# A change to a kernel

A Trainium2 kernel in raw Bass. Each change is traced through the code before it is run; then its result is given, and at the end why.

## The kernel

This version passes the check below. Parts that the changes do not touch are left out, as marked.

~~~python
from contextlib import ExitStack
import concourse.bass as bass
from concourse import mybir
P = 128
F32, F16 = mybir.dt.float32, mybir.dt.float16
I32, U32 = mybir.dt.int32, mybir.dt.uint32
ALU = mybir.AluOpType
ACT = mybir.ActivationFunctionType
AX = mybir.AxisListType
ENG = mybir.EngineType
ds = bass.ds
W_SCALE = 64.0
# ... lines 13 to 16 left out
def wait_from_first(eng, sem, value):
    if not (isinstance(value, int) and value <= 0):
        eng.wait_ge(sem, value)
def build(nc, a, out):
    N, D = a["x"].shape
    E = a["src"].shape[0]
    R = a["L0_gnn_W"].shape[0]
    NX = a["L0_ffn_Wr"].shape[1]
    H = a["L0_ffn_W1"].shape[2]
    NT = ceil_div(N, P)
    LAST = N - (NT - 1) * P
    ET = ceil_div(E, P)
    EC = ceil_div(ET, P)
    KC = D // P
    HC = H // P
    UNROLL = 8
    PAIRS = ET + NT - 1
    PW = ceil_div(PAIRS, UNROLL) * UNROLL
    DUMMY = NT
# ... lines 36 to 42 stand in the diff
        def sem(name):
            return whole.enter_context(nc.semaphore(name))
        def sb(name, shape, dt, ctx=whole):
            return ctx.enter_context(nc.sbuf_tensor(name, shape, dt))
# ... lines 47 to 51 left out
        ones = sb("ones", [P, P], F32)
# ... lines 53 to 60 left out
        consts_ready, steps = sem("consts_ready"), sem("dve_steps")
        done_steps = [0]
        def link(dve, ins):
            done_steps[0] += 1
            ins.then_inc(steps, 1)
            dve.wait_ge(steps, done_steps[0])
        def inverse_of_root(dve, result, root, value):
            link(dve, nc.vector.reciprocal(result[:], root[:]))
            link(dve, nc.vector.tensor_tensor(result[:], result[:], value[:], ALU.mult))
            link(dve, nc.vector.tensor_tensor(root[:], root[:], result[:], ALU.add))
            link(dve, nc.vector.tensor_scalar(root[:], root[:], 0.5, None, ALU.mult))
# ... lines 72 to 78 stand in the diff
            RD = (R + 1) * D
            X_GROUPS = ((0, 2), (2, 6), (6, 14), (14, NT))
            MID = 2047.0
            assert N <= 4096 and PAIRS < 2048
# ... lines 83 to 94 left out
            ystage = sb("ystage", [P, 2, R, D], F32, s2)
# ... lines 96 to 99 left out
            rstd = [sb(f"rstd{g}", [P, b - f], F32, s2) for g, (f, b) in enumerate(X_GROUPS)]
            shift = [sb(f"shift1{g}", [P, b - f], F32, s2) for g, (f, b) in enumerate(X_GROUPS)]
# ... lines 102 to 108 stand in the diff
            before_end = sb("before_end", [P, EC, PW], F16, s2)
            iota_pair = sb("iota_pair", [P, PW], F32, s2)
            tile_no = sb("tile_no", [P, EC], F32, s2)
            iota_rel = sb("iota_rel", [P, R], F32, s2)
            first_i, last_i, last_s = (sb(n, [P, EC], I32, s2) for n in ("first_i", "last_i", "last_s"))
            last_m, first, last, span, totals, carry, begin, end, is_last, beyond, begin_v, end_v, offset = (
                sb(n, [P, EC], F32, s2) for n in (
# ... lines 116 to 125 left out
            edge_diag = sb("edge_diag", [P, 2, P], F32, s2)
# ... lines 127 to 133 left out
            p_edge = ps("p_edge", s2)
# ... lines 135 to 144 left out
            par_turned, par_kept = sem("par_turned"), sem("par_kept")
            spans_ready, prefix_made, prefix_kept = sem("spans_ready"), sem("prefix_made"), sem("prefix_kept")
# ... lines 147 to 152 stand in the diff
            run_cnt_ready, counts_stored, counts_loaded = sem("run_cnt_ready"), sem("counts_stored"), sem("counts_loaded")
# ... lines 154 to 160 stand in the diff
                        return g, t - f
            def piece(q):
                return slice(q * 512, min((q + 1) * 512, RD))
            with nc.Block() as block:
                @block.sync
                def _(sp):
                    def load_x(g):
# ... lines 168 to 171 left out
                        if b == NT:
                            sp.dma_start(xs[0:LAST, NT - 1, :], x[(NT - 1) * P:N, :]).then_inc(x_loaded[g], 16)
                    def load_runs():
                        for t, i in ((run_dst_i, dst), (run_typ_i, typ)):
                            sp.dma_start(t[0:FULL_L, :], i[0:FULL_L * ET].rearrange("(p e) -> p e", e=ET)).then_inc(runs_loaded, 16)
                            sp.dma_start(t[FULL_L:FULL_L + 1, 0:TAIL_L], i[FULL_L * ET:E].rearrange("(p e) -> p e", p=1)
                                         ).then_inc(runs_loaded, 16)
                    def bounce_counts():
                        sp.wait_ge(run_cnt_ready, 1)
                        sp.dma_start(counts.rearrange("(p e) -> p e", e=ET), run_cnt[:]).then_inc(counts_stored, 16)
# ... lines 182 to 214 left out
                        if t == 20:
                            bounce_counts()
# ... lines 217 to 223 stand in the diff
                @block.gpsimd
                def _(pool):
                    imp = dict(allow_small_or_imprecise_dtypes=True)
# ... lines 227 to 232 stand in the diff
                    pool.memset(src_i[:, EC - 1, :], 0).then_inc(pads_set, 1)
                    pool.memset(typ_i[:, EC - 1, :], 0).then_inc(pads_set, 1)
                    pool.memset(cnt_f[:, EC - 1, :], 0.0).then_inc(pads_set, 1)
                    pool.memset(run_dst_i[:], -1).then_inc(pads_set, 1)
                    pool.memset(run_typ_i[:], 0).then_inc(pads_set, 1)
                    pool.iota(iota_row[:], [[1, P]], base=0, channel_multiplier=0, **imp).then_inc(consts_ready, 1)
                    pool.iota(iota_col[:], [[P, NT]], base=0, channel_multiplier=1, **imp).then_inc(consts_ready, 1)
                    pool.iota(iota_pair[:], [[1, PW]], base=0, channel_multiplier=0, **imp).then_inc(consts_ready, 1)
                    pool.iota(iota_rel[:], [[1, R]], base=0, channel_multiplier=0, **imp).then_inc(consts_ready, 1)
                    pool.iota(tile_no[:], [[P, EC]], base=0, channel_multiplier=1, **imp).then_inc(consts_ready, 1)
                    pool.affine_select(out=lower[:], in_=ones[:], compare_op=ALU.is_gt, fill=0.0,
                                       base=0, pattern=[[1, P]], channel_multiplier=-1).then_inc(consts_ready, 1)
                    pool.affine_select(out=upper[:], in_=ones[:], compare_op=ALU.is_gt, fill=0.0,
                                       base=0, pattern=[[-1, P]], channel_multiplier=1).then_inc(consts_ready, 1)
                @block.tensor
                def _(pe):
                    nr = raw.shape[0]
                    def turn(t):
                        pe.wait_ge(xn_made, t + 1)
                        for c in range(KC):
                            mm = pe.transpose(p_turn[t % 2][:, c * P:(c + 1) * P], xs[:, t, c * P:(c + 1) * P], ident[:])
                        mm.then_inc(turned, 1)
                    def product(t, q):
# ... lines 256 to 264 left out
                        for n, (xp, wp, c) in enumerate(terms):
                            mm = pe.matmul(o, xt[:, t % 2, xp, c * P:(c + 1) * P], wp[:, c, piece(q)],
                                           start=(n == 0), stop=(n == len(terms) - 1))
                        mm.then_inc(y_made if q < NY else root_made, 1)
                    def pair_columns(parts, made):
                        for k, values in enumerate(parts):
                            for c in range(EC):
# ... lines 272 to 278 stand in the diff
                        for q in range(NY + 1):
# ... lines 280 to 289 stand in the diff
                            pair_columns((off_h,), off_made)
                        if t == 10:
                            pe.wait_ge(blk_kept, 1)
# ... lines 293 to 306 stand in the diff
                                      ).then_inc(carried_made, 1)
                        if t == 18:
                            pe.wait_ge(carried_kept, 1)
                            pe.wait_ge(params_loaded, 48)
                            pe.transpose(p_edge[:, 0:nr], raw[:], ident[0:nr, 0:nr]).then_inc(par_turned, 1)
# ... lines 312 to 316 left out
                def _(act):
# ... lines 318 to 365 left out
                def _(dve):
# ... lines 367 to 414 left out
                    def find_begins():
# ... lines 416 to 420 left out
                        ins = V.tensor_tensor(begin[:], p_edge[:, 0:EC], carry[:], ALU.add)
                        ins.then_inc(prefix_kept, 1)
                        dve.wait_ge(prefix_kept, 1)
                        V.tensor_tensor(begin_v[:], begin[:], beyond[:], ALU.add)
                        V.tensor_tensor(offset[:], first[:], begin[:], ALU.subtract)
                        link(dve, V.tensor_tensor(end[:], begin[:], span[:], ALU.add))
# ... lines 427 to 432 stand in the diff
                        link(dve, ins)
                        for c in range(EC):
                            V.scalar_tensor_tensor(pair_hot[:, c, :], iota_pair[:], begin_v[:, c:c + 1],
                                                   before_end[:, c, :], ALU.is_ge, ALU.mult).then_inc(hot_ready, 1)
                    def keep_blocks():
                        dve.wait_ge(off_made, 1)
                        V.tensor_tensor(blk_raw[:], p_edge[:, 0:PW], iota_pair[:], ALU.add).then_inc(blk_kept, 1)
# ... lines 440 to 442 left out
                    def keep_dst():
                        dve.wait_ge(dst_made, 1)
                        link(dve, V.tensor_scalar(rel_from[:], blk_f[:], -float(P), MID, ALU.mult, ALU.add))
# ... lines 446 to 452 stand in the diff
                        V.memset(same[:, ET:ET + 1], 0.0)
                        V.tensor_copy(run_typ[:], run_typ_i[:])
                        link(dve, V.tensor_copy(run_dst[:], run_dst_i[:]))
                        V.tensor_tensor(same[:, 1:ET], run_dst[:, 1:ET], run_dst[:, 0:ET - 1], ALU.is_equal)
                        V.tensor_scalar(at_first[:], run_dst[:], run_dst[:, 0:1], None, ALU.is_equal)
                        V.tensor_scalar(at_last[:], run_dst[:], run_dst[:, ET - 1:ET], None, ALU.is_equal)
                        V.tensor_scalar(edge_diag[:, 0, :], ident[:], run_dst[:, 0:1], None, ALU.mult)
                        link(dve, V.tensor_scalar(edge_diag[:, 1, :], ident[:], run_dst[:, ET - 1:ET], None, ALU.mult))
                        V.engine_nop().then_inc(diag_ready, 1)
                    def type_hots():
                        link(dve, V.tensor_tensor(type_hot[:], run_typ[:].unsqueeze(1).to_broadcast([P, R, ET]),
                                                  iota_rel[:].unsqueeze(2).to_broadcast([P, R, ET]), ALU.is_equal))
# ... lines 465 to 477 left out
                    def carry_masks():
                        dve.wait_ge(ends_made, 1)
                        V.scalar_tensor_tensor(from_left[:], p_edge[:, 0:P], run_dst[:, ET - 1:ET], lower[:], ALU.is_equal, ALU.mult)
                        link(dve, V.scalar_tensor_tensor(from_right[:], p_edge[:, P:2 * P], run_dst[:, 0:1], upper[:],
                                                         ALU.is_equal, ALU.mult))
                        V.engine_nop().then_inc(masks_ready, 1)
                    def keep_carried():
                        dve.wait_ge(carried_made, 1)
                        V.tensor_copy(carried[:].rearrange("p a r -> p (a r)"), p_edge[:, 0:2 * R]).then_inc(carried_kept, 1)
# ... lines 487 to 505 left out
                    def keep_params():
                        dve.wait_ge(par_turned, 1)
                        V.tensor_copy(params[:], p_edge[:, 0:params.shape[1]]).then_inc(par_kept, 1)
                    V.memset(acc[:, NT, :], 0.0)
                    statistics(0)
                    shifts(0)
                    turned_lo(0)
# ... lines 513 to 519 stand in the diff
                        wait_from_first(dve, y_stored[t % 2], 32 * (t // 2))
                        evict(t, 2)
# ... lines 522 to 527 left out
                            find_spans()
                        if t == 2:
# ... lines 530 to 544 stand in the diff
                            count_ahead(range(0, 2))
                        if t == 9:
# ... lines 547 to 550 left out
                        if t == 11:
                            keep_dst()
                            count_ahead(range(7, R))
                            count_behind(range(0, 1))
# ... lines 555 to 561 stand in the diff
                            ends_counts()
                        if t == 16:
# ... lines 564 to 578 left out
        w1h = sb("w1h", [P, KC * NX, H], F16)
        w1l = sb("w1l", [P, KC * NX, H], F16)
        w2 = sb("w2", [P, 2 * NX, HC // 2, 2, D], F16)
        TG = 5
        NG = NT // TG
# ... lines 584 to 593 stand in the diff
            PIECES = 4 * KC * NX
# ... lines 595 to 607 stand in the diff
            def w_part(n, part):
                i, half = n // 2 % (KC * NX), n % 2
                if n < PIECES // 2:
# ... lines 611 to 653 stand in the diff
                    V = nc.vector
                    def weigh(p):
                        wait_from_first(dve, summed, p - HOTS + 1)
                        V.tensor_scalar(hot_w[:, p % HOTS, :], iota_row[:], dst_rel[:, p:p + 1], weight[:, p:p + 1],
                                        ALU.is_equal, ALU.mult).then_inc(hots_weighed, 1)
                    def blocks_of(p):
                        return nc.values_load_multi_w_load_instructions(
                            blk[0:1, p:p + UNROLL], engines=(ENG.DVE,), min_val=0, max_val=DUMMY,
                            skip_runtime_bounds_check_because="clamped to DUMMY on chip")[1]
                    def add(p, no):
                        dve.wait_ge(summed, p + 1)
                        wait_from_first(dve, added, p)
                        here = acc[:, ds(no, 1), :].rearrange("p a d -> p (a d)")
                        V.tensor_tensor(here, p_sum[p % SUMS][:, 0:D], here, ALU.add).then_inc(added, 1)
                    def weight_lo(n):
                        dve.wait_ge(w_hi, n + 1)
                        V.scalar_tensor_tensor(w_part(n, 1), staged(n), W_SCALE, w_part(n, 0),
                                               ALU.mult, ALU.subtract).then_inc(w_lo, 1)
                    for p in range(AHEAD):
                        weigh(p)
                    for p in range(PAIRS):
                        if p % UNROLL == 0:
                            nos = blocks_of(p)
                        add(p, nos[p % UNROLL])
                        if p + AHEAD < PAIRS:
                            weigh(p + AHEAD)
                        n, off = divmod(p - LO_FROM, LO_EVERY)
                        if off == 0 and 0 <= n < PIECES:
                            weight_lo(n)
# ... lines 683 to 685 left out
        tile_expert = sb("tile_expert", [P, ST], I32)
        b2_loaded = sem("b2_loaded")
# ... lines 688 to 693 stand in the diff
            var_eps, std, rstd = (arr(n, [2, 2, TG]) for n in ("var_eps4", "std4", "rstd4"))
            shift, stretch = arr("shift", [2, TG]), arr("stretch", [NT])
            iota_e, iota_slot, trash = arr("iota_e", [NX]), arr("iota_slot", [ST]), arr("trash", [1])
# ... lines 697 to 705 stand in the diff
            rounded, tiles_f, end_e, begin_e = (arr(n, [NX]) for n in ("rounded", "tiles_f", "end_e", "begin_e"))
            where = arr("where", [2, NT])
            scaled, slot_no, slot_tile, slot_row = (arr(n, [2, NT]) for n in ("scaled", "slot_no", "slot_tile", "slot_row"))
            expert_f, expert_c = arr("expert_f", [ST]), arr("expert_c", [ST])
            x_in_f = x_in[:].rearrange("p b t d -> p (b t d)")
            HALF_N = float(N // 2)
# ... lines 712 to 723 left out
            x1_ready, x1_stored = sem("x1_ready"), sem("x1_stored")
# ... lines 725 to 728 left out
            gate_ready, gate_stored = sem("gate_ready"), sem("gate_stored")
# ... lines 730 to 732 left out
            with nc.Block() as block:
                @block.sync
                def _(sp):
                    def load(g):
                        par = g % 2
                        if g == NG - 1:
                            sp.dma_start(x_in[:, par, 0:TG - 1, :], row_group(g * TG, TG - 1, x)).then_inc(x_in_loaded[par], 16)
# ... lines 740 to 749 stand in the diff
                            sp.wait_ge(xn_ready, TG * g)
                            sp.dma_start(row_group((g - 1) * TG, TG, xn_table)[:, :, 0:D], xn[:, (g - 1) % 2, :, :]
# ... lines 752 to 758 stand in the diff
                    sp.wait_ge(gate_stored, 16)
                @block.gpsimd
                def _(pool):
                    imp = dict(allow_small_or_imprecise_dtypes=True)
                    pool.iota(iota_e[:], [[1, NX]], base=0, channel_multiplier=0, **imp).then_inc(iotas_ready, 1)
                    pool.iota(iota_slot[:], [[1, ST]], base=0, channel_multiplier=0, **imp).then_inc(iotas_ready, 1)
                    pool.iota(trash[:], [[0, 1]], base=N + 1, channel_multiplier=1, **imp).then_inc(iotas_ready, 1)
                    pool.memset(ones_h[:], 1.0).then_inc(iotas_ready, 1)
                    pool.affine_select(out=later_h[:], in_=ones[:], compare_op=ALU.is_ge, fill=0.0,
                                       base=0, pattern=[[-1, P]], channel_multiplier=1).then_inc(iotas_ready, 1)
                @block.scalar
                def _(act):
# ... lines 771 to 803 left out
                def _(pe):
                    def turn(n):
                        pe.wait_ge(xn_ready, n + 1)
                        wait_from_first(pe, kept, n - 1)
                        for c in range(KC):
                            mm = pe.transpose(p_turn[n % 2][:, c * P:(c + 1) * P],
                                              xn[:, n // TG % 2, n % TG, c * P:(c + 1) * P], ident[:])
                        mm.then_inc(turned, 1)
                    pe.wait_ge(rows_loaded, 32)
                    turn(0)
                    for n in range(NT):
# ... lines 815 to 818 left out
                        for c in range(KC):
                            mm = pe.matmul(p_logit[bank][:, at * NX:(at + 1) * NX], xn_t[:, n % 4, c * P:(c + 1) * P],
                                           wr[:, c, :], start=(c == 0), stop=(c == KC - 1))
                        mm.then_inc(tile_logit, 1)
# ... lines 823 to 827 left out
                    for u in range(2 * NG):
                        pe.wait_ge(token_hots, u + 1)
                        pe.wait_ge(row_hots, u + 1)
                        for t in range(TG):
                            mm = pe.matmul(p_slot[:, 0:2 * ST], row_hot[:, u % 2, t, :],
                                           slot_hot[:, u % 2, t, :, :].rearrange("p a s -> p (a s)"),
                                           start=(u + t == 0), stop=(u == 2 * NG - 1 and t == TG - 1))
                        mm.then_inc(hots_used, 1)
                @block.vector
                def _(dve):
                    V = nc.vector
# ... lines 839 to 846 stand in the diff
                            ins = V.bn_stats(stats[:, t, :], acc[:, g * TG + t, :])
                        link(dve, ins)
                        for t in range(TG):
# ... lines 850 to 854 left out
                    def roots(g):
                        h = g % 2
                        dve.wait_ge(root_ready, g + 1)
                        if g > 1:
                            dve.wait_ge(xn_ready, TG * (g - 1))
# ... lines 860 to 930 left out
                    for u in range(2 * NG):
                        k, tiles = u % 2, slice(u // 2 * TG, (u // 2 + 1) * TG)
                        wait_from_first(dve, hots_used, u - 1)
                        V.tensor_tensor(slot_hot[:, k, :, 0, :], iota_slot[:].unsqueeze(1).to_broadcast([P, TG, ST]),
                                        slot_tile[:, k, tiles].unsqueeze(2).to_broadcast([P, TG, ST]),
                                        ALU.is_equal).then_inc(tile_hots, 1)
                        V.tensor_tensor(row_hot[:, k, :, :], iota_row[:].unsqueeze(1).to_broadcast([P, TG, P]),
                                        slot_row[:, k, tiles].unsqueeze(2).to_broadcast([P, TG, P]), ALU.is_equal
                                        ).then_inc(row_hots, 1)
                        if u == 0:
                            dve.wait_ge(ratio_ready, 1)
# ... lines 942 to 951 stand in the diff
                    link(dve, V.tensor_scalar(expert_c[:], expert_f[:], float(NX - 1), None, ALU.min))
                    V.tensor_copy(tile_expert[:], expert_c[:])
                    dve.wait_ge(hots_used, 2 * NG)
# ... lines 955 to 959 left out
        with ExitStack() as s5:
# ... lines 961 to 981 left out
            rows_in = [sem("slot_rows_in0"), sem("slot_rows_in1")]
# ... lines 983 to 989 left out
            def experts_of(engine, lo, n):
                return nc.values_load_multi_w_load_instructions(
                    tile_expert[0:1, ds(lo, n)], engines=(engine,), min_val=0, max_val=NX - 1,
                    skip_runtime_bounds_check_because="clamped on chip")[1]
# ... lines 994 to 999 left out
            with nc.Block() as block:
                @block.sync
                def _(sp):
                    sp.dma_start(b2_rows[:], a["L0_ffn_b2"].partition_broadcast(P)).then_inc(b2_loaded, 16)
                @block.gpsimd
                def _(pool):
                    def gather(s, half, par):
                        if exists(s):
                            pool.wait_ge(read_set, s + 1)
                            wait_from_first(pool, turned, s - 1)
                            wait_from_first(pool, gate_kept, s - 1)
                            pool.sem_inc(issue_clear)
                            pool.indirect_dma_start(
                                out=rows[:, par, :], out_offset=None, in_=xn_table[:, :],
                                in_offset=bass.IndirectOffsetOnAxis(ap=read_now[:, par:par + 1], axis=0),
                            ).then_inc(rows_in[par], 16)
                    def add_out(s, half, par):
                        if exists(s):
                            pool.wait_ge(add_set, s + 1)
                            pool.wait_ge(y_ready, s + 1)
                            if not (isinstance(s, int) and s == 0):
                                pool.wait_ge(y_added[1 - par], 16 * (half + par))
                            pool.sem_inc(issue_clear)
                            pool.indirect_dma_start(
                                out=out[:, :], out_offset=bass.IndirectOffsetOnAxis(ap=add_now[:, par:par + 1], axis=0),
                                in_=y[:, par, :], in_offset=None, compute_op=ALU.add,
                            ).then_inc(y_added[par], 16)
                    gather(0, 0, 0)
                    gather(1, 0, 1)
                    for s in range(ST):
                        gather(s + 2, s // 2 + 1, s % 2)
                        add_out(s - 2, s // 2 - 1, s % 2)
                    add_out(ST - 2, (ST - 2) // 2, (ST - 2) % 2)
                    add_out(ST - 1, (ST - 1) // 2, (ST - 1) % 2)
                    pool.wait_ge(y_added[0], 16 * (ST // 2))
                    pool.wait_ge(y_added[1], 16 * (ST // 2))
                @block.scalar
                def _(act):
                    def set_read(s, half, par):
                        if exists(s):
                            wait_from_first(act, rows_in[par], 16 * half)
                            nc.scalar.activation(read_now[:, par:par + 1], slot_read[:, ds(s, 1)], ACT.Copy).then_inc(read_set, 1)
                    def set_add(s, half, par):
                        if exists(s):
                            wait_from_first(act, y_added[par], 16 * half)
                            nc.scalar.activation(add_now[:, par:par + 1], slot_add[:, ds(s, 1)], ACT.Copy).then_inc(add_set, 1)
# ... lines 1046 to 1075 left out
                def _(pe):
                    def turn(s, half, par):
                        if exists(s):
                            pe.wait_ge(rows_in[par], 16 * half + 16)
                            for c in range(KC):
                                mm = pe.transpose(p_x[:, c * P:(c + 1) * P], rows[:, par, c * P:(c + 1) * P], ident[:])
                            mm.then_inc(turned, 1)
                    def up(s, par, expert, hc):
# ... lines 1084 to 1088 left out
                        for c in range(KC):
                            at = ds(expert * (KC * H) + (c * H + hc * P), P)
                            for n, (wp, xp) in enumerate(((w1h_f, xe_h), (w1h_f, xe_l), (w1l_f, xe_h))):
                                mm = pe.matmul(p_h[k][:, q * P:(q + 1) * P], wp[:, at], xp[:, par, c, :],
                                               start=(c + n == 0), stop=(c == KC - 1 and n == 2))
                        if q == HALF - 1:
                            mm.then_inc(hidden_made, 1)
                    def down(s, par, expert, hc):
# ... lines 1097 to 1102 left out
                        mm = pe.matmul(p_y[par][:, 0:D], h_l[:, par, hc * P:(hc + 1) * P], w2_f[:, ds(at, D)],
                                       start=False, stop=(hc == HC - 1))
                        if hc == HC - 1:
                            mm.then_inc(y_made, 1)
# ... lines 1107 to 1124 left out
                def _(dve):
                    V = nc.vector
                    def apply_ln(s, par, expert):
                        if exists(s):
                            dve.wait_ge(turned, s + 1)
                            wait_from_first(dve, xe_ready, s)
                            V.tensor_copy(gate_now[:, s % 4:s % 4 + 1], rows[:, par, ds(expert + D, 1)]).then_inc(gate_kept, 1)
                            for c in range(KC):
                                V.tensor_scalar(xe[:, c, :], p_x[:, c * P:(c + 1) * P], params[:, ds(expert * KC + (G0 + c), 1)],
                                                params[:, ds(expert * KC + (B0 + c), 1)], ALU.mult, ALU.add).then_inc(xe_made, 1)
# ... lines 1135 to 1187 left out
~~~

## The check

Each version is built for the chip and then run in the instruction-level simulator with its race detector on. The run must end, and the outputs must be finite and agree with the reference within bounds. A version can fail by a data race, a semaphore race, a deadlock, NaN or inf, wrong values, a read of memory that it has not written, or a refusal by the build. The simulator fills memory that was never written with NaN and refuses most reads of bytes that still belong to an earlier tile. The race detector takes semaphore waits and drains, with what follows from them, as order. Queue order serves between TensorE's matmuls and transposes, except in the row-tile case below; on another engine it does not order a compute instruction's write after an earlier compute instruction's read, whatever the distance. It also counts as data races, when nothing orders them, two engines on one PSUM bank and 32-partition quadrant, reads included; two matmuls from different row tiles of one tiling mode into one bank and quadrant; and two Pool instructions in which different Q7 cores both read or both write the same 16 partitions, the cores being counted from each operand's start partition. A wait on an engine's compute instruction covers its earlier compute instructions. Most reads of SBUF or PSUM bytes last written under another tensor's name are refused, padding included.

## Change 1, to the kernel above

~~~diff
--- before.py
+++ after.py
@@ -36,7 +36,8 @@
     ST = (2 * N) // P + NX
     assert PW <= 512 and ST % 2 == 0 and KC == 2 and NT % 2 == 1 and D == 256
     x, src, dst, typ = a["x"], a["src"], a["dst"], a["edge_type_8"]
-    y_table = nc.dram_tensor("y_table", (N * R, D), F32).ap()
+    TABLE_LAST = -(-LAST // 16) * 16
+    y_table = nc.dram_tensor("y_table", (((NT - 1) * P + TABLE_LAST) * R, D), F32).ap()
     counts = nc.dram_tensor("counts", (ET * P,), F32).ap()
     xn_table = nc.dram_tensor("xn_table", (NT * P, D + NX), F32).ap()
     with ExitStack() as whole:
@@ -72,7 +73,9 @@
             link(dve, nc.vector.reciprocal(result[:], root[:]))
         dst_rel = sb("dst_rel", [P, PW], F32)
         weight = sb("weight", [P, PW], F32)
-        row_idx = sb("row_idx", [P, PW], U32)
+        row_idx = sb("row_idx", [P, EC * P], U32)
+        RING = 32
+        tile_need = sb("tile_need", [P, PW], I32)
         blk = sb("blk", [P, PW], I32)
         with ExitStack() as s2:
             NY = R * D // 512
@@ -102,7 +105,8 @@
             dst_i = sb("dst_i", [P, EC, P], I32, s2)
             src_i = sb("src_i", [P, EC, P], I32, s2)
             typ_i = sb("typ_i", [P, EC, P], I32, s2)
-            dst_h, src_h, typ_h, off_h = (sb(n, [P, EC, P], F16, s2) for n in ("dst_h", "src_h", "typ_h", "off_h"))
+            dst_h, src_h, typ_h, off_h, tile_h = (sb(n, [P, EC, P], F16, s2) for n in ("dst_h", "src_h", "typ_h", "off_h", "tile_h"))
+            ident_h = sb("ident_h", [P, P], F16, s2)
             cnt_f = sb("cnt_f", [P, EC, P], F32, s2)
             cnt_hi, cnt_lo = sb("cnt_hi", [P, EC, P], F16, s2), sb("cnt_lo", [P, EC, P], F16, s2)
             pair_hot = sb("pair_hot", [P, EC, PW], F16, s2)
@@ -147,6 +151,7 @@
             hot_ready = sem("hot_ready")
             off_made, blk_kept, dst_made, dst_kept = sem("off_made"), sem("blk_kept"), sem("dst_made"), sem("dst_kept")
             seg_made, row_kept = sem("seg_made"), sem("row_kept")
+            tile_made, tile_kept = sem("tile_made"), sem("tile_kept")
             diag_ready, ends_made, masks_ready = sem("diag_ready"), sem("ends_made"), sem("masks_ready")
             ends_counted = sem("ends_counted")
             carried_made, carried_kept = sem("carried_made"), sem("carried_kept")
@@ -154,7 +159,7 @@
             cnt_split, cnt_made = sem("cnt_split"), sem("cnt_made")
             bias_loaded = sem("bias_loaded")
             y_rows = y_table[0:(NT - 1) * P * R, :].rearrange("(t p r) d -> t p (r d)", p=P, r=R)
-            y_last = y_table[(NT - 1) * P * R:N * R, :].rearrange("(p r) d -> p (r d)", r=R)
+            y_last = y_table[(NT - 1) * P * R:((NT - 1) * P + TABLE_LAST) * R, :].rearrange("(p r) d -> p (r d)", r=R)
             def group_of(t):
                 for g, (f, b) in enumerate(X_GROUPS):
                     if t < b:
@@ -217,7 +222,7 @@
                     for q in range(NY):
                         sp.wait_ge((y_left, y_right)[q // 2], 2 * (NT - 1) + q % 2 + 1)
                         sp.dma_start(y_last[:, 2 * q * D:2 * (q + 1) * D],
-                                     ystage[0:LAST, (NT - 1) % 2, 2 * q:2 * (q + 1), :].rearrange("p r d -> p (r d)")
+                                     ystage[0:TABLE_LAST, (NT - 1) % 2, 2 * q:2 * (q + 1), :].rearrange("p r d -> p (r d)")
                                      ).then_inc(y_stored[(NT - 1) % 2], 16)
                     sp.wait_ge(y_stored[0], 32 * (NT // 2) + 16 * NY)
                     sp.wait_ge(y_stored[1], 32 * (NT // 2))
@@ -227,6 +232,8 @@
                     pool.memset(ones[:], 1.0).then_inc(ident_base, 1)
                     pool.wait_ge(ident_base, 1)
                     pool.affine_select(out=ident[:], in_=ones[:], compare_op=ALU.is_equal, fill=0.0,
+                                       base=0, pattern=[[-1, P]], channel_multiplier=1).then_inc(consts_ready, 1)
+                    pool.affine_select(out=ident_h[:], in_=ones[:], compare_op=ALU.is_equal, fill=0.0,
                                        base=0, pattern=[[-1, P]], channel_multiplier=1).then_inc(consts_ready, 1)
                     pool.memset(xs[:, NT - 1, :], 0.0).then_inc(pads_set, 1)
                     pool.memset(dst_i[:, EC - 1, :], -1).then_inc(pads_set, 1)
@@ -272,7 +279,7 @@
                                 mm = pe.matmul(p_edge[:, 0:PW], values[:, c, :], pair_hot[:, c, :],
                                                start=(k + c == 0), stop=(k == len(parts) - 1 and c == EC - 1))
                         mm.then_inc(made, 1)
-                    pe.wait_ge(consts_ready, 8)
+                    pe.wait_ge(consts_ready, 9)
                     turn(0)
                     for t in range(NT):
                         pe.wait_ge(xt_lo, t + 1)
@@ -280,10 +287,21 @@
                             product(t, q)
                             if q == 1 and t + 1 < NT:
                                 turn(t + 1)
-                        if t == 3:
+                        if t == 2:
                             pe.wait_ge(spans_ready, 1)
+                            for c in range(EC):
+                                pe.matmul(p_edge[:, c * P:(c + 1) * P], src_h[:, c, :], ident_h[:], start=True, stop=False)
+                                mm = pe.matmul(p_edge[:, c * P:(c + 1) * P], typ_h[:, c, :], ident_h[:], start=False, stop=True)
+                            mm.then_inc(seg_made, 1)
+                        if t == 4:
+                            pe.wait_ge(row_kept, 1)
                             pe.matmul(p_edge[:, 0:EC], lower[:], span[:], start=True, stop=True)
                             pe.matmul(p_edge[:, EC:2 * EC], ones[:], span[:], start=True, stop=True).then_inc(prefix_made, 1)
+                        if t == 6:
+                            pe.wait_ge(prefix_kept, 1)
+                            pe.wait_ge(diag_ready, 1)
+                            pe.matmul(p_edge[:, 0:2 * P], ones[:], edge_diag[:].rearrange("p a b -> p (a b)"),
+                                      start=True, stop=True).then_inc(ends_made, 1)
                         if t == 8:
                             pe.wait_ge(masks_ready, 1)
                             pe.wait_ge(hot_ready, EC)
@@ -293,14 +311,9 @@
                             pair_columns((dst_h,), dst_made)
                         if t == 12:
                             pe.wait_ge(dst_kept, 1)
-                            pair_columns((src_h, typ_h), seg_made)
-                        if t == 5:
-                            pe.wait_ge(prefix_kept, 1)
-                            pe.wait_ge(diag_ready, 1)
-                            pe.matmul(p_edge[:, 0:2 * P], ones[:], edge_diag[:].rearrange("p a b -> p (a b)"),
-                                      start=True, stop=True).then_inc(ends_made, 1)
+                            pair_columns((tile_h,), tile_made)
                         if t == 15:
-                            pe.wait_ge(row_kept, 1)
+                            pe.wait_ge(tile_kept, 1)
                             pe.wait_ge(ends_counted, 1)
                             pe.matmul(p_edge[:, 0:R], from_left[:], tail_cnt[:], start=True, stop=True)
                             pe.matmul(p_edge[:, R:2 * R], from_right[:], head_cnt[:], start=True, stop=True
@@ -427,6 +440,7 @@
                         link(dve, V.tensor_tensor(end_v[:], end[:], is_last[:], ALU.add))
                         for c in range(EC):
                             V.tensor_scalar(off_h[:, c, :], ones[:], offset[:, c:c + 1], None, ALU.mult)
+                            V.tensor_scalar(tile_h[:, c, :], ones[:], tile_no[:, c:c + 1], None, ALU.mult)
                     def pair_hots():
                         for c in range(EC):
                             ins = V.tensor_scalar(before_end[:, c, :], iota_pair[:], end_v[:, c:c + 1], None, ALU.is_lt)
@@ -446,7 +460,10 @@
                         V.tensor_tensor(dst_rel[:], rel_from[:], p_edge[:, 0:PW], ALU.add).then_inc(dst_kept, 1)
                     def keep_rows():
                         dve.wait_ge(seg_made, 1)
-                        V.tensor_scalar(row_idx[:], p_edge[:, 0:PW], MID * R, None, ALU.add).then_inc(row_kept, 1)
+                        V.tensor_scalar(row_idx[:], p_edge[:, 0:EC * P], MID * R, None, ALU.add).then_inc(row_kept, 1)
+                    def keep_tiles():
+                        dve.wait_ge(tile_made, 1)
+                        V.tensor_scalar(tile_need[:], p_edge[:, 0:PW], 1.0, None, ALU.add).then_inc(tile_kept, 1)
                     def run_marks():
                         dve.wait_ge(runs_loaded, 64)
                         V.memset(same[:, 0:1], 0.0)
@@ -513,7 +530,7 @@
                     for q in range(NY + 1):
                         weight_lo(q)
                     dve.wait_ge(bias_loaded, 16)
-                    dve.wait_ge(consts_ready, 8)
+                    dve.wait_ge(consts_ready, 9)
                     for t in range(NT):
                         if t + 1 < NT:
                             turned_lo(t + 1)
@@ -530,15 +547,16 @@
                             statistics(2)
                         if t == 3:
                             shifts(2)
+                            keep_rows()
                             run_marks()
                         if t == 4:
+                            type_hots()
+                        if t == 5:
                             find_begins()
-                        if t == 5:
-                            type_hots()
                         if t == 6:
-                            carry_masks()
                             pair_hots()
                         if t == 7:
+                            carry_masks()
                             statistics(3)
                         if t == 8:
                             shifts(3)
@@ -555,7 +573,7 @@
                         if t == 12:
                             count_behind(range(1, 4))
                         if t == 13:
-                            keep_rows()
+                            keep_tiles()
                             count_behind(range(4, 6))
                         if t == 14:
                             count_behind(range(6, R))
@@ -584,10 +602,10 @@
         assert NT == TG * NG and NG % 2 == 1 and NG >= 3
         def row_group(t, n, ap):
             return ap[ds(t * P, n * P), :].rearrange("(t p) d -> p t d", p=P)
-        x_in = sb("x_in", [P, 2, TG, D], F32)
-        x_in_loaded = [sem("x_in_loaded0"), sem("x_in_loaded1")]
+        x_first = sb("x_first", [P, TG, D], F32)
+        x_in_loaded, x_first_loaded = [sem("x_in_loaded0"), sem("x_in_loaded1")], sem("x_first_loaded")
         with ExitStack() as s3:
-            RING, UNIT, HOTS, SUMS = 16, 2, 8, 4
+            UNIT, HOTS, SUMS = 2, 8, 4
             UNITS = RING // UNIT
             AHEAD = 6
             HALF_H = H // 2
@@ -595,13 +613,15 @@
             LO_FROM, LO_EVERY = 6, 5
             gathered = sb("gathered", [P, RING, D], F32, s3)
             hot_w = sb("hot_w", [P, HOTS, P], F32, s3)
-            wstage = [sb(f"wstage{k}", [P, HALF_H], F32, s3) for k in range(2)]
+            x_first_f = x_first[:].rearrange("p t d -> p (t d)")
+            wstage = [x_first_f[:, k * HALF_H:(k + 1) * HALF_H] for k in range(2)]
+            assert 2 * HALF_H <= TG * D
             p_sum = [ps(f"p_sum{k}", s3) for k in range(SUMS)]
             rows_in = [sem(f"edge_rows_in{u}") for u in range(UNITS)]
             hots_weighed, summed, added = sem("hots_weighed"), sem("summed"), sem("added")
             w_loaded = [sem("w_piece0_loaded"), sem("w_piece1_loaded")]
             w_hi, w_lo = sem("w_hi"), sem("w_lo")
-            gather_clear = sem("gather_clear")
+            gather_clear, tiles_in = sem("gather_clear"), sem("tiles_in")
             w1_src = a["L0_ffn_W1"].rearrange("e (c k) h -> (e c) k h", k=P)
             w2_src = a["L0_ffn_W2"].rearrange("e (f q k) d -> (e f) k q d", f=2, k=P)
             assert LO_FROM + LO_EVERY * PIECES < PAIRS
@@ -611,43 +631,59 @@
                     return (w1h, w1l)[part][:, i, half * HALF_H:(half + 1) * HALF_H]
                 return w2[:, i, half * HC // 4:(half + 1) * HC // 4, part, :]
             def staged(n):
-                return wstage[n % 2][:] if n < PIECES // 2 else wstage[n % 2][:].rearrange("p (q d) -> p q d", d=D)
+                return wstage[n % 2] if n < PIECES // 2 else wstage[n % 2].rearrange("p (q d) -> p q d", d=D)
             with nc.Block() as block:
                 @block.sync
                 def _(sp):
-                    for n in range(PIECES):
+                    for t in range(0, ET, UNIT):
+                        n = min(UNIT, ET - t)
+                        sp.wait_ge(rows_in[t // UNIT % UNITS], 16 * (UNIT * (t // RING) + n))
+                        sp.sem_inc(tiles_in, n)
+                @block.gpsimd
+                def _(pool):
+                    for t in range(ET):
+                        if t % UNIT == 0 and t + UNIT > RING:
+                            pool.wait_ge(summed, t + UNIT - RING + NT - 1)
+                            pool.sem_inc(gather_clear)
+                        pool.indirect_dma_start(
+                            out=gathered[:, (t + 1) % RING, :], out_offset=None, in_=y_table[:, :],
+                            in_offset=bass.IndirectOffsetOnAxis(ap=row_idx[:, t:t + 1], axis=0),
+                        ).then_inc(rows_in[t // UNIT % UNITS], 16)
+                @block.scalar
+                def _(act):
+                    def load(n):
                         i, half = n // 2 % (KC * NX), n % 2
-                        wait_from_first(sp, w_lo, n - 1)
+                        wait_from_first(act, w_lo, n - 1)
                         if n < PIECES // 2:
                             source = w1_src[i, :, half * HALF_H:(half + 1) * HALF_H]
                         else:
                             source = w2_src[i, :, half * HC // 4:(half + 1) * HC // 4, :]
-                        sp.dma_start(staged(n), source).then_inc(w_loaded[n % 2], 16)
-                    for g in range(2):
-                        sp.dma_start(x_in[:, g, :, :], row_group(g * TG, TG, x)).then_inc(x_in_loaded[g], 16)
-                @block.gpsimd
-                def _(pool):
-                    for p in range(PAIRS):
-                        if p % UNIT == 0 and p >= RING:
-                            pool.wait_ge(summed, p - RING + UNIT)
-                            pool.sem_inc(gather_clear)
-                        pool.indirect_dma_start(
-                            out=gathered[:, p % RING, :], out_offset=None, in_=y_table[:, :],
-                            in_offset=bass.IndirectOffsetOnAxis(ap=row_idx[:, p:p + 1], axis=0),
-                        ).then_inc(rows_in[p // UNIT % UNITS], 16)
-                @block.scalar
-                def _(act):
+                        act.dma_start(staged(n), source).then_inc(w_loaded[n % 2], 16)
+                    load(0)
+                    load(1)
                     for n in range(PIECES):
                         act.wait_ge(w_loaded[n % 2], 16 * (n // 2) + 16)
                         nc.scalar.activation(w_part(n, 0), staged(n), ACT.Copy, scale=W_SCALE).then_inc(w_hi, 1)
+                        if n + 2 < PIECES:
+                            load(n + 2)
+                    act.wait_ge(w_lo, PIECES)
+                    act.dma_start(x_first[:], row_group(0, TG, x)).then_inc(x_first_loaded, 16)
                 @block.tensor
                 def _(pe):
+                    def tiles_of(p):
+                        return nc.values_load_multi_w_load_instructions(
+                            tile_need[0:1, p:p + UNROLL], engines=(ENG.PE,), min_val=0, max_val=ET,
+                            skip_runtime_bounds_check_because="a tile's number and one")[1]
+                    tiles_needed = pe.alloc_register("tiles_needed")
                     for p in range(PAIRS):
+                        if p % UNROLL == 0:
+                            need = tiles_of(p)
                         pe.wait_ge(hots_weighed, p + 1)
-                        if p % UNIT == 0:
-                            pe.wait_ge(rows_in[p // UNIT % UNITS], 16 * (UNIT * (p // RING) + min(UNIT, PAIRS - p)))
+                        pe.reg_alu(tiles_needed, need[p % UNROLL], 1, ALU.max)
+                        pe.wait_ge(tiles_in, tiles_needed)
                         wait_from_first(pe, added, p - SUMS + 1)
-                        pe.matmul(p_sum[p % SUMS][:, 0:D], hot_w[:, p % HOTS, :], gathered[:, p % RING, :],
+                        pe.matmul(p_sum[p % SUMS][:, 0:D], hot_w[:, p % HOTS, :],
+                                  gathered[:, ds(need[p % UNROLL] % RING, 1), :].rearrange("p a d -> p (a d)"),
                                   start=True, stop=True).then_inc(summed, 1)
                 @block.vector
                 def _(dve):
@@ -688,6 +724,7 @@
         with ExitStack() as s4:
             def arr(name, shape, dt=F32):
                 return sb(name, [P] + list(shape), dt, s4)
+            x_in = arr("x_in", [2, TG, D])
             xn = arr("xn", [2, TG, D])
             xn_t = arr("xn_t", [4, D])
             stats, mv = arr("stats4", [TG, 6]), arr("mv4", [2, TG, 2])
@@ -697,9 +734,10 @@
             later_h, ones_h = arr("later_h", [P], F16), arr("ones_h", [P], F16)
             not_first = arr("not_first", [NX, NT])
             valid, far, tok_c = (arr(n, [NT]) for n in ("valid", "far", "tok_c"))
-            hot_k = arr("hot_k", [2, NT, NX])
+            hot_k = x_first_f[:, 0:2 * NT * NX].rearrange("p (k t e) -> p k t e", k=2, e=NX)
             top = [arr(f"top{k}", [NT]) for k in range(2)]
-            rest, both, gate = (arr(n, [NT, NX]) for n in ("rest", "both", "gate"))
+            rest, both, gate = (x_first_f[:, (2 + n) * NT * NX:(3 + n) * NT * NX].rearrange("p (t e) -> p t e", e=NX) for n in range(3))
+            assert 5 * NT * NX <= TG * D
             which, gap, ratio, one_more = (arr(n, [NT]) for n in ("which", "gap", "ratio", "one_more"))
             wk = arr("wk", [2, NT])
             chosen = arr("chosen", [NX, NT], F16)
@@ -740,10 +778,12 @@
                             sp.dma_start(x_in[0:LAST, par, TG - 1, :], x[(NT - 1) * P:N, :]).then_inc(x_in_loaded[par], 16)
                         else:
                             sp.dma_start(x_in[:, par, :, :], row_group(g * TG, TG, x)).then_inc(x_in_loaded[par], 16)
+                    load(1)
+                    load(2)
                     for g in range(NG + 1):
                         if g < NG:
                             sp.wait_ge(x1_ready, g + 1)
-                            if g + 2 < NG:
+                            if g > 0 and g + 2 < NG:
                                 load(g + 2)
                             sp.dma_start(row_group(g * TG, TG, out), acc[:, g * TG:(g + 1) * TG, :]).then_inc(x1_stored, 16)
                         if g > 0:
@@ -752,7 +792,7 @@
                                          ).then_inc(xn_stored[(g - 1) % 2], 16)
                     sp.dma_start(out[NT * P:N + P, :], acc[0:N + P - NT * P, NT, :]).then_inc(x1_stored, 16)
                     sp.wait_ge(gate_ready, 1)
-                    sp.dma_start(row_group(0, NT, xn_table)[:, :, D:D + NX], gate[:]).then_inc(gate_stored, 16)
+                    sp.dma_start(row_group(0, NT, xn_table)[:, :, D:D + NX], gate).then_inc(gate_stored, 16)
                     sp.wait_ge(x1_stored, 16 * (NG + 1))
                     sp.wait_ge(xn_stored[0], 16 * ((NG + 1) // 2))
                     sp.wait_ge(xn_stored[1], 16 * (NG // 2))
@@ -839,8 +879,12 @@
                     BIG = 12582912.0
                     def residual(g):
                         nodes = acc[:, g * TG:(g + 1) * TG, :]
-                        dve.wait_ge(x_in_loaded[g % 2], 16 * (g // 2) + (32 if g == NG - 1 else 16))
-                        V.scalar_tensor_tensor(nodes, nodes, 0.0, x_in[:, g % 2, :, :], ALU.max, ALU.add).then_inc(x1_ready, 1)
+                        if g == 0:
+                            dve.wait_ge(x_first_loaded, 16)
+                        else:
+                            dve.wait_ge(x_in_loaded[g % 2], 16 * ((g - 1) // 2) + (32 if g == NG - 1 else 16))
+                        nodes_x = x_in[:, g % 2, :, :] if g > 0 else x_first[:]
+                        V.scalar_tensor_tensor(nodes, nodes, 0.0, nodes_x, ALU.max, ALU.add).then_inc(x1_ready, 1)
                     def moments(g):
                         dve.wait_ge(x1_ready, g + 1)
                         for t in range(TG):
@@ -942,10 +986,10 @@
                             link(dve, V.tensor_scalar(one_more[:], ratio[:], 1.0, None, ALU.add))
                             link(dve, V.reciprocal(wk[:, 0, :], one_more[:]))
                             link(dve, V.tensor_tensor(wk[:, 1, :], wk[:, 0, :], ratio[:], ALU.mult))
-                            V.tensor_tensor(rest[:], hot_k[:, 1, :, :], wk[:, 1, :].unsqueeze(2).to_broadcast([P, NT, NX]), ALU.mult)
-                            link(dve, V.tensor_tensor(both[:], hot_k[:, 0, :, :], wk[:, 0, :].unsqueeze(2).to_broadcast([P, NT, NX]),
+                            V.tensor_tensor(rest, hot_k[:, 1, :, :], wk[:, 1, :].unsqueeze(2).to_broadcast([P, NT, NX]), ALU.mult)
+                            link(dve, V.tensor_tensor(both, hot_k[:, 0, :, :], wk[:, 0, :].unsqueeze(2).to_broadcast([P, NT, NX]),
                                                       ALU.mult))
-                            V.tensor_tensor(gate[:], both[:], rest[:], ALU.add).then_inc(gate_ready, 1)
+                            V.tensor_tensor(gate, both, rest, ALU.add).then_inc(gate_ready, 1)
                     link(dve, V.tensor_tensor(ended[:], end_e[:].unsqueeze(1).to_broadcast([P, ST, NX]),
                                               iota_slot[:].unsqueeze(2).to_broadcast([P, ST, NX]), ALU.is_le))
                     link(dve, V.tensor_reduce(expert_f[:], ended[:], AX.X, ALU.add))
~~~

### Trace

1. Hunks in order:
   - `y_table` and `y_last` grow to `TABLE_LAST` rows.
   - `row_idx` becomes `[P, EC*P]`; `RING = 32` moves out; `tile_need` I32 is new.
   - `tile_h`, `ident_h`, `tile_made`, `tile_kept` are new.
   - The last store reads `ystage[0:TABLE_LAST]`.
   - Pool adds one `consts_ready` increment; PE and DVE wait for 9.
   - PE's uses of `p_edge` are reordered: rows t=2, prefix t=4, ends t=6, tiles t=12.
   - DVE gains `tile_h` writes and `keep_tiles`; `keep_rows`, `type_hots`, `find_begins` and `carry_masks` move.
   - `x_first` replaces the outer `x_in`; `wstage` becomes its views.
   - Gathers go per edge tile; SP forwards `rows_in` into `tiles_in`; ACT loads weights; PE picks its slot by register.
   - `x_in` goes into s4; `hot_k`, `rest`, `both`, `gate` become views of `x_first`.
   - SP's loads and the residual's waits are renumbered.

2. Sizes. `t == 20` on SP, `NT == TG*NG`, odd `NG` and `N <= 4096` give NT=25, NG=5. `PW <= 512` gives ET <= 488, EC <= 4, so `EC*P <= 512` fp32 fits one bank.

3. Constants. Pool's increments are ident, ident_h, iota_row, iota_col, iota_pair, iota_rel, tile_no, lower, upper: nine, matching both printed waits. The two selects read `ones` on the same partitions with the same cores, after `pool.wait_ge(ident_base, 1)`.

4. Table tail. Are `ystage` rows LAST..TABLE_LAST written? `pool.memset(xs[:, NT - 1, :], 0.0)` makes padded inputs finite, and PE's product covers all columns of `xt`. The eviction lines are left out, and whole-tile eviction is not shown. Shapes agree: `TABLE_LAST*R` rows on both sides. Gathered indices stay below N*R.

5. New row matmuls. `src_h[:, c, :]` stationary times `ident_h` gives out[m, j] = src_h[j, m]; `typ_h` adds to it. Column c*P+j is edge tile c*P+j, as `tile_no` (base 0, step P) counts. Does c=1's `start=True` spoil c=0? The Trainium skill's PSUM page says first_mm clears bits over the whole bank and not data; c=0's pair has finished, so its data stands.
   Ordering: are `src_h` and `typ_h` written before `spans_ready`? Their writes lie in left-out lines. If made on DVE up to `find_spans()`, the wait covers them; the printed lines do not settle it.

6. `p_edge` handovers, PE write then the waited DVE read:
   - t=2 rows; DVE t=3 `keep_rows`, `row_kept`; PE t=4 waits for it.
   - t=4 prefix; DVE t=5 `find_begins`, `prefix_kept`; PE t=6 waits, also for `diag_ready` from DVE t=3.
   - t=6 ends; DVE t=7 `carry_masks` links, then `masks_ready`; PE t=8 waits, also `hot_ready` from DVE t=6.
   - t=8 `off_made`, then `blk_kept` at 10, `dst_kept` at 12.
   - t=12 tiles; DVE t=13 `keep_tiles`, `tile_kept`; PE t=15 waits.

   Each DVE step is reached with only earlier PE tiles done, so no circle appears. `type_hots` at t=4 follows `run_marks` at t=3, whose `link` waits cover `run_typ`. `tile_h` is written at DVE t=5 before `dst_kept` at t=11, which covers it.

7. `tile_need`. `tile_h` holds at most 511, exact in fp16. A pair's column sums one hot tile, plus 1, so 1..ET. `end_v` adds `is_last`, apparently carrying trailing pairs into the last tile; a column with no hot tile would give 1, still legal. The read `p:p + UNROLL` ends at PW, a multiple of 8, all written by `keep_tiles`.

8. Ring. Tile t lands in slot (t+1)%32, and the reader uses need%32 = (tile+1)%32: consistent. At t=32 Pool overwrites slots 1 and 2 (tiles 0, 1) after `summed >= 32+2-32+24 = 26`. Pairs with tile <= 1 number at most 2+24 = 26: enough. At t=100: tiles 68 and 69 go; pairs through tile 69 number at most 94, and 100-30+24 = 94.
   Can that wait block? Pair 93 has tile <= 93, and tiles 0..99 are issued. In general pair t-7 needs tile <= t-7. The final wait lies below PAIRS.

9. `rows_in`. Unit sem at t=0 waits 32; at t=32 waits 64; an odd last tile waits 16 more than full rounds. Both DMAs of a unit share a sem, but SP waits for their sum, as the DMA page's full-increment rule needs. Can next-round increments meet an older wait? Pool at t follows pair t-7, whose tile is at least t-31, so need >= t-30; PE had waited for `tiles_in >= t-30`, which SP gives only after passing the older wait. At t=32, pair 25 has need >= 2. Closed, with equality.
   Data order runs DMA, SP wait, `sem_inc`, PE wait, matmul. SP also consumes every tile before the block ends.

10. Weights on ACT. `load(n+2)` waits `w_lo >= n+1`; `weight_lo(n)` waits `w_hi >= n+1`, so the activation and DVE's read of that half are complete. The last `x_first` load waits for all PIECES. DVE reaches `weight_lo(n)` at p=6+5n independent of later loads, so there is no circle. All accesses use the name `x_first`, whose bytes a DMA writes first. ACT issues through hardware descriptors, with fp32 on both sides.

11. s4 loads. SP: 1 to half 1, 2 to half 0, then 3 after `x1_ready >= 2`, 4 after `>= 3`. Waits: g=1 sem1 16, g=2 sem0 16, g=3 sem1 32, g=4 sem0 16+32 = 48 against 16+32 supplied. Rows past LAST of group 4 still hold group 2's data under `x_in`. `x_first` is read under `x_first_loaded`. The new `x_in` reuses s3 bytes across a block boundary.

12. `hot_k` overwrites `x_first` after `residual(0)` read it. DVE order alone would not serve, but `moments(0)` waits `x1_ready >= 1`. Offsets 0, 400, 600, 800 end at 1000 of 1280 for NX=8, and the assert holds the general case. `gate` keeps its shape for the store.

13. Space. `gathered` grows 16 KiB; outer `x_in` of 10 KiB becomes 5; `wstage` goes; `tile_need` adds under 2 KiB. H and NX are not printed, so the total cannot be formed; it may be close to the limit.

14. Weighing. No printed line yields a fault. The riskiest visible new access is the overwrite of a ring slot, closed exactly by `pool.wait_ge(summed, t + UNIT - RING + NT - 1)`. Residual doubts are the unseen writers of `src_h`, SBUF space, and register operands on PE. The forecast is a pass.

Verdict before the run: it passes the check (chance of passing: 75 in 100).

### Result

The version passed the check. It also gave the right result on a Trainium2 chip.

## Why change 1 passed

A near version failed with a semaphore race:

~~~text
SemaphoreRace: DVE (I-16571) waits for semaphore $159 x_in_loaded0 >= 16, which can be met by Activation (I-4219) (incremented it to 16) and also by SP (I-16087) (incremented it to 32): on hardware the wait may pass after either.
~~~

From that version to this one:

~~~diff
--- before.py
+++ after.py
@@ -604,5 +604,5 @@
             return ap[ds(t * P, n * P), :].rearrange("(t p) d -> p t d", p=P)
         x_first = sb("x_first", [P, TG, D], F32)
-        x_in_loaded = [sem("x_in_loaded0"), sem("x_in_loaded1")]
+        x_in_loaded, x_first_loaded = [sem("x_in_loaded0"), sem("x_in_loaded1")], sem("x_first_loaded")
         with ExitStack() as s3:
             UNIT, HOTS, SUMS = 2, 8, 4
@@ -668,5 +668,5 @@
                             load(n + 2)
                     act.wait_ge(w_lo, PIECES)
-                    act.dma_start(x_first[:], row_group(0, TG, x)).then_inc(x_in_loaded[0], 16)
+                    act.dma_start(x_first[:], row_group(0, TG, x)).then_inc(x_first_loaded, 16)
                 @block.tensor
                 def _(pe):
@@ -880,5 +880,8 @@
                     def residual(g):
                         nodes = acc[:, g * TG:(g + 1) * TG, :]
-                        dve.wait_ge(x_in_loaded[g % 2], 16 * (g // 2) + (32 if g == NG - 1 else 16))
+                        if g == 0:
+                            dve.wait_ge(x_first_loaded, 16)
+                        else:
+                            dve.wait_ge(x_in_loaded[g % 2], 16 * ((g - 1) // 2) + (32 if g == NG - 1 else 16))
                         nodes_x = x_in[:, g % 2, :, :] if g > 0 else x_first[:]
                         V.scalar_tensor_tensor(nodes, nodes, 0.0, nodes_x, ALU.max, ALU.add).then_inc(x1_ready, 1)
~~~

The easiest place to break was the hand-over of the first residual rows. They arrive as `x_first`, loaded by ACT after `act.wait_ge(w_lo, PIECES)`, once every weight piece is done. Groups 1 to 4 arrive as `x_in`, loaded by SP, which now starts `load(2)` without any wait.

In the near version ACT's load incremented `x_in_loaded[0]`, and so did SP's `load(2)` (par 0). `residual(0)` waits for 16 there. The message names these parties: Activation takes the semaphore to 16, SP to 32, and on hardware the wait may pass after either. If SP's load landed first, `x_first` could be read before its data was there.

This version gives ACT's load `x_first_loaded`, which has one increment and one wait of 16. The others are renumbered by `(g - 1) // 2`. Semaphore 0 gets 16 from `load(2)`, then 32 more from the two DMAs of `load(4)`, so the waits are 16 and 48. Semaphore 1 gets 16 from `load(1)` and 16 more from `load(3)`, so its waits are 16 and 32. `load(3)` and `load(4)` come only after `x1_ready` reaches 2 and 3, so the earlier wait has passed before the next increment.

The rule, that a wait may not be met by an increment ordered neither after the wait nor after the increments it counts, lies behind the message. The DMA page agrees: one semaphore per in-flight slot, not one per stream.

The trace in hindsight. Step 11 decided it: its counts, 16 and 48 on semaphore 0 and 16 and 32 on semaphore 1, recount correctly. It did not ask which engine's increment could meet `residual(0)`'s wait, which is the near version's fault; step 10 only mentions the `x_first` load, and step 14 named the ring slot as riskiest instead. The ring recount (26 at t=32, 94 at t=100) is right and needed too. The result settles the doubts of steps 4, 5, 13 and 14 for this run: the `ystage` tail, the left-out writers of `src_h` and `typ_h`, SBUF space and the register operand on PE. Steps 4 and 5 rested on left-out lines; the count NT=25 is an inference from `t == 20` and the asserts.

To carry over. When one load of a double-buffered stream moves to another engine and buffer, check for each wait that no other engine's unordered increment on the same semaphore can satisfy it, and renumber the waits that remain.
